# A change to a kernel

A Trainium2 kernel in raw Bass for eight cores. Each change is traced through the code before it is run; then its result is given, and at the end why.

## The inputs

From the reference program:

~~~python
kernel_name = 'mk_sandwich_d1_jaxref_1024_a1d1f6'
def setup_inputs(seed: int = 0):
    np.random.seed(seed)
    _w = jnp.asarray
    def _L0_attn_setup():
        import math
        import jax, jax.numpy as jnp
        import numpy as np
        B, T, E, H, L = (2, 2048, 1024, 16, 1024)
        key = jax.random.key(seed)
        ks = jax.random.split(key, 11)
        w = lambda k, shape: jax.random.normal(k, shape, jnp.float32) * 0.02
        return {'x': jax.random.normal(ks[0], (B, T, E), jnp.float32), 'Wq': w(ks[1], (E, E)), 'bq': jnp.zeros((E,), jnp.float32), 'Wk': w(ks[2], (E, E)), 'bk': jnp.zeros((E,), jnp.float32), 'Wv': w(ks[3], (E, E)), 'bv': jnp.zeros((E,), jnp.float32), 'Wl': w(ks[4], (E, L)), 'bl': jnp.zeros((L,), jnp.float32), 'Wo': w(ks[5], (L, E)), 'bo': jnp.zeros((E,), jnp.float32)}
    _L0_attn_in = _L0_attn_setup()
    def _L0_ffn_setup():
        import jax, jax.numpy as jnp
        import numpy as np
        B, S, D = (8, 4096, 1024)
        E, R, K = (6, 16, 2)
        key = jax.random.key(seed)
        ks = jax.random.split(key, 9)
        sc = 0.02
        return {'x': jax.random.normal(ks[0], (B, S, D), jnp.float32), 'base_W': jax.random.normal(ks[1], (D, D), jnp.float32) * sc, 'base_b': jax.random.normal(ks[2], (D,), jnp.float32) * sc, 'shared_A': jax.random.normal(ks[3], (R, D), jnp.float32) * sc, 'shared_B': jax.random.normal(ks[4], (D, R), jnp.float32) * sc, 'routed_A': jax.random.normal(ks[5], (E, R, D), jnp.float32) * sc, 'routed_B': jax.random.normal(ks[6], (E, D, R), jnp.float32) * sc, 'router_W': jax.random.normal(ks[7], (E, D), jnp.float32) * sc, 'router_b': jax.random.normal(ks[8], (E,), jnp.float32) * sc}
    _L0_ffn_in = _L0_ffn_setup()
    _d = {
        "L0_attn_x": _L0_attn_in["x"],
        "L0_attn_Wq": _L0_attn_in["Wq"],
        "L0_attn_bq": _L0_attn_in["bq"],
        "L0_attn_Wk": _L0_attn_in["Wk"],
        "L0_attn_bk": _L0_attn_in["bk"],
        "L0_attn_Wv": _L0_attn_in["Wv"],
        "L0_attn_bv": _L0_attn_in["bv"],
        "L0_attn_Wl": _L0_attn_in["Wl"],
        "L0_attn_bl": _L0_attn_in["bl"],
        "L0_attn_Wo": _L0_attn_in["Wo"],
        "L0_attn_bo": _L0_attn_in["bo"],
        "L0_ffn_base_W": _L0_ffn_in["base_W"],
        "L0_ffn_base_b": _L0_ffn_in["base_b"],
        "L0_ffn_shared_A": _L0_ffn_in["shared_A"],
        "L0_ffn_shared_B": _L0_ffn_in["shared_B"],
        "L0_ffn_routed_A": _L0_ffn_in["routed_A"],
        "L0_ffn_routed_B": _L0_ffn_in["routed_B"],
        "L0_ffn_router_W": _L0_ffn_in["router_W"],
        "L0_ffn_router_b": _L0_ffn_in["router_b"],
    }
    _x0 = _d["L0_attn_x"]
    _d["L0_attn_x"] = jax.random.normal(jax.random.fold_in(jax.random.key(seed), 1), (16, 2048, 1024), dtype=_x0.dtype)
    del _x0
    return _d
~~~

## The kernel

This version passes the check below. Parts that the changes do not touch are left out, as marked.

~~~python
import numpy as np
import ml_dtypes
from contextlib import ExitStack
import concourse.bass as bass
import concourse.mybir as mybir
from concourse.bass_utils import run_bass_kernel_spmd
F32 = mybir.dt.float32
BF16 = mybir.dt.bfloat16
U32 = mybir.dt.uint32
AF = mybir.ActivationFunctionType
ALU = mybir.AluOpType
NSEQ = 2
T = 2048
D = 1024
NCH = 8
SLT = 512
EPS = 1e-5
SHIFT = 3.0
VJ = 16 * 130
NA = 118
NT = NSEQ * 16
NSTEP = NSEQ * 8 * 8 * 8
NM = NSTEP // 2
NU = 120
PARTS = {"q": 8, "k": 8, "v0": 8, "v1": 8, "fv": 8, "bo": 8, "z": 8, "y": 9, "h": 1,
         "fb": 1, "ti": 1, "tu": 1, "t3": 1, "th": 1}
SMALL = ("h", "ti", "tu", "t3", "th")
def where(g):
    if g < 8 * NU:
        u, s = divmod(g, 8)
        if u < 64:
            return u, s, s == 7, 0, u % 8, u // 8, None
        return u, s, s == 7, 1, (u - 64) // 8, u % 8, None
    u, s = divmod(g - 8 * NU, 4)
    return NU + u, s, s == 3, 1, 7, u % 8, u // 8
def score_end(seq, tq, j):
    return 8 * ((j * 8 + tq) if seq == 0 else (64 + tq * 8 + j)) + 8
class Plan:
    def __init__(self):
        self.steps = []
        self.at, self.fills = {}, [0] * 8
        self.ring, self.rn = list(range(8)), 0
        self.front, self.tail, self.evn = True, False, 0
        self.tail_groups = set()
        self.ev = {}
        self.m = 0
        self.due, self.mark = {}, {}
        self.xn, self.xfree, self.xslot = 0, [None] * 6, {}
        self.xcount = [0] * 6
        self.ln_no, self.xn_slot, self.xn_wait, self.xn_free = {}, {}, {}, [None] * 4
        self.rs_no, self.rs = {}, 0
        self.kqn, self.kqslot, self.kqcount = 0, {}, [0] * 4
# ... lines 53 to 58 left out
        self.filler = []
        self.build()
    def next_bank(self, big):
        if len(self.ring) == 2 and not big:
            return self.ring[self.rn % 2]
        b = self.ring[self.rn % len(self.ring)]
        self.rn += 1
        return b
    def take(self, key, b):
        self.fills[b] += 1
        self.at[key] = (b, self.fills[b])
        if self.tail:
            self.tail_groups.add(key)
    def evict_engine(self):
        if not self.front:
            return "V"
        self.evn += 1
        return "V" if self.evn % 2 else "S"
    def later(self, dm, st):
        if self.tail:
            self.emit(st)
        else:
            self.due.setdefault(self.m + dm, []).append(st)
    def tick(self):
        for st in self.due.pop(self.m, []):
            self.emit(st)
    def past(self, name, dm):
        return lambda: self.tail or name in self.mark and self.m >= self.mark[name] + dm
    def take_x(self, key, last):
        slot = self.xn % (6 if self.front else 3)
        self.xn += 1
        self.xcount[slot] += 1
        self.xslot[key] = (slot, self.xcount[slot], self.xfree[slot])
        self.xfree[slot] = last
    def rstd(self, kind, n):
        self.rs += 1
        self.rs_no[kind, n] = self.rs
    def emit(self, st):
        kind = st[0]
        if kind in PARTS:
            key, part = st[:-1], st[-1]
            if part == 0:
                self.take(key, self.next_bank(kind not in SMALL))
            self.steps.append(st)
            if part == PARTS[kind] - 1:
                self.group_end(key)
            return
        if kind == "px":
            self.take_x(st[1:], ("xn", st[1:]))
        elif kind == "ln":
            n = len(self.ln_no)
            self.ln_no[st[1:]] = n
            xs = n % (4 if self.front else 2)
            self.xn_slot[st[1:]] = xs
            self.xn_wait[st[1:]] = self.xn_free[xs]
            self.rstd("a", n)
        elif kind == "gexp":
            self.mark["e", st[1]] = self.m
        elif kind == "ln3":
            self.mark["x", st[1]] = self.m
            self.rstd("x", st[1])
        elif kind == "ga":
            self.mark["ga", st[1]] = self.m
            self.gates += 4
        elif kind == "gb":
            self.mark["gb", st[1]] = self.m
            self.gates += 4
        elif kind == "ffn0":
            self.gates += 4
        elif kind == "lu":
            self.mark["l", st[1]] = self.m
        elif kind == "ust":
            u = st[1]
            self.u_done.setdefault(u % 8, []).append(self.m)
        self.steps.append(st)
# ... lines 134 to 181 left out
    def kq_slot(self, key):
        s = self.kqn % 4
        self.kqn += 1
        self.kqcount[s] += 1
        self.kqslot[key] = (s, self.kqcount[s])
    def parts(self, *key):
        cost = {"h": 8 * NA / 512.0}.get(key[0], 1.0)
        return [(cost, key + (i,), None) for i in range(PARTS[key[0]])]
    def run(self, pieces):
        for _, st, _ in pieces:
            self.emit(st)
    def add(self, st, cost=0.0, ready=None):
        self.filler.append((cost, st, ready))
    @staticmethod
    def held(group, ready):
        return [(group[0][0], group[0][1], ready)] + group[1:]
    @staticmethod
    def within(group, item, at=4):
        return group[:at] + [item] + group[at:]
    def in1_ln(self, t):
        out = [(0.0, ("ln", 1, t), None)]
        if t + 3 < 16:
            out.append((0.0, ("px", 1, t + 3), None))
        return out
    def build(self):
        self.build_front()
        self.build_first_half()
        self.build_second_half()
        self.build_stream()
        self.build_last()
    def build_front(self):
        emit = self.emit
        def ln0(t):
            if t < 16:
                emit(("ln", 0, t))
                if t + 6 < 16:
                    emit(("px", 0, t + 6))
        def tile0(t):
            ln0(t + 2)
            emit(("ti", 0, t, 0))
        for t in range(6):
            emit(("px", 0, t))
        emit(("ones0",))
        for h in range(2):
            for i in range(NCH):
                self.take(("fk", h, i), i)
            for i in range(NCH):
                self.ev["fk", h, i] = self.evict_engine()
            self.steps.append(("fk", h))
        for i in range(2):
            emit(("fb", "k", i, 0))
            ln0(i)
        for g in range(2 * NCH):
            self.run(self.parts("fv", g % NCH, g // NCH))
            if g % 4:
                tile0(3 * (g // 4) + g % 4 - 1)
        for h in range(2):
            emit(("fb", "v", h, 0))
        for sl in range(3):
            self.run(self.parts("k", 0, sl, 0))
            tile0(12 + sl)
        self.run(self.parts("q", 0, 0, 0))
        tile0(15)
        self.run(self.parts("k", 0, 3, 0))
        for sl in range(4):
            self.run(self.parts("v0", sl, 0))
        self.front = False
        self.front_fills = list(self.fills)
    def head_pair(self, j):
        out = []
        for sl in range(4):
            out += self.parts("k", 0, sl, j) if j > 0 else []
            if j == 0:
                out += self.parts("q", 0, sl, 0) if sl > 0 else []
                continue
            if j == 2:
                out += self.within(self.parts("q", 0, sl, j), (2.0, ("ti", 1, sl, 0), None))
                if sl < 2:
                    out += self.in1_ln(sl + 2)
            else:
                out += self.parts("q", 0, sl, j)
            out += self.parts("v0", sl, j)
        return out
    def build_first_half(self):
        ones = []
        for sl in range(4):
# ... lines 268 to 274 left out
            if sl < 3:
                for tt in range(3, -1, -1):
                    t = (sl + 1) * 4 + tt
                    i = len(qs) * (2 * tt + 2) // 9
                    qs[i] = self.within(qs[i], (2.0, ("ti", 1, t, 0), None))
                    i = len(qs) * (2 * tt + 1) // 9 - 1
                    qs.insert(i, self.in1_ln(t))
            ones += qs
            if sl == 2:
                ones.append([(0.0, ("rows",), None)])
        filler = self.filler
        self.need = {}
        self.emit(("fold_end",))
        for t in range(3):
            self.add(("px", 1, t))
        filler += self.head_pair(0)
        hp = self.head_pair(1)
# ... lines 292 to 295 left out
        self.need[1] = len(filler)
# ... lines 297 to 305 left out
        self.n_in = len(filler)
        self.total0 = cost0()
    def u_ready(self, n):
        if n >= NT - 2:
            return ("ul", n) in self.mark and self.m >= self.mark["ul", n] + 1
        p = n // 2
        return p in self.u_done and len(self.u_done[p]) == (8 if n < 16 else 1) and self.m >= self.u_done[p][-1] + 1
    def build_second_half(self):
        filler, add, parts, past, held = self.filler, self.add, self.parts, self.past, self.held
        def u_ready(n):
            return lambda: self.u_ready(n)
# ... lines 317 to 322 left out
        def late(n):
            return n == NT - 4
        def t3_of(n):
            return [(2.0, ("t3", n, 0), past(("x", n), 3))]
        def h_of(n):
            return held(parts("h", n), past(("t", n), 1))
        def th_of(n):
            return [(0.25, ("th", n, 0), past(("gb", n), 1))]
        def y_of(n, h):
            y = parts("y", n, h)
            return y[:8] + held(y[8:], past(("h", n), 1))
        def gates(n, i):
            if i == 0:
                add(("ga", n), 0.0, past(("e", n), 1))
            else:
                add(("gb", n), 0.0, past(("ga", n), 1))
# ... lines 339 to 367 left out
        self.n_mid = len(filler)
# ... lines 369 to 388 left out
        filler += y0[:8] + y1[:8] + th_of(c) + y0[8:] + y1[8:]
    def build_stream(self):
        filler, n_in = self.filler, self.n_in
        self.ring, self.rn = [6, 7], 0
        rate0 = self.total0 / (NM // 2 - 8.0)
        credit = 0.0
        n_all = len(filler)
        part1 = sum(c for c, _, _ in filler[n_in:self.at_late])
        part2 = sum(c for c, _, _ in filler[self.at_late:self.n_mid])
        queued = 0.0
        def rate_of(m):
            if m < NM // 2:
                return rate0
            left = part1 - queued
            if m < NM - 31:
                return min(max(left, 0.0) / (NM - 31.0 - m), 6.0)
            if m < NM - 15:
                return min(max(left + part2, 0.0) / (NM - 15.0 - m), 6.0)
            return 5.5
        for m in range(NM):
            self.m = m
            self.tick()
            while m % 32 == 0 and n_all - len(filler) < (n_in if m == NM // 2 else self.need.get(m // 32, 0)):
                cost, st, _ = filler.pop(0)
                self.emit(st)
                credit -= cost
                if n_all - len(filler) > n_in:
                    queued += cost
            self.steps.append(("qk", 2 * m))
            self.steps.append(("qk", 2 * m + 1))
            rate = rate_of(m)
            credit = min(credit + rate, 1.6 * rate)
            while filler and credit > 0 and (filler[0][2] is None or filler[0][2]()):
                cost, st, _ = filler.pop(0)
                self.emit(st)
                credit -= cost
                if n_all - len(filler) > n_in:
                    queued += cost
            if m > 0:
                self.values(2 * m - 2)
                self.values(2 * m - 1)
        self.values(NSTEP - 2)
        self.values(NSTEP - 1)
        for m in range(NM, NM + 3):
            self.m = m
            self.tick()
    def values(self, g):
        u, s, end, seq, tq, j, half = where(g)
        self.steps.append(("pv", g))
        if not end:
            return
        if seq == 0:
            self.later(1, ("ust", u))
            if tq == 7:
                self.whole_pairs.add(j)
                self.steps.append(("kv", j, tuple(self.k_store.get(j, [])), tuple(self.v_store.get(j, []))))
        elif j == 7 and half is not None:
            self.mark["ul", NT - 2 + half] = self.m
        elif j == 7:
            self.steps.append(("usb", 8 + tq))
            self.u_done[8 + tq] = [self.m]
            if tq % 2 == 1 and tq // 2 + 2 < 4:
                self.later(2, ("ldq", tq // 2 + 2))
    def build_last(self):
        self.tail = True
        self.ring, self.rn = list(range(8)), 0
        filler, emit, parts = self.filler, self.emit, self.parts
        c, d = NT - 2, NT - 1
        def drain(keep, units=1e9):
            while len(filler) > keep and units > 0:
                cost, st, _ = filler.pop(0)
                emit(st)
                units -= cost
# ... lines 462 to 484 left out
def build_nc():
    nc = bass.Bass("TRN2", target_bir_lowering=False, detect_race_conditions=False)
    dx = nc.dram_tensor("x", [NSEQ, T, D], F32, kind="ExternalInput").ap()
    dw = {n: nc.dram_tensor(n, [D, D], F32, kind="ExternalInput").ap()
          for n in ("wq", "wkT", "wvT", "wl", "wo", "bwT")}
    dastk = nc.dram_tensor("astk", [D, NA], F32, kind="ExternalInput").ap()
    dbstk = nc.dram_tensor("bstk", [112, D], F32, kind="ExternalInput").ap()
    dbcols = nc.dram_tensor("bcols", [128, 32], F32, kind="ExternalInput").ap()
    drows = nc.dram_tensor("rows", [2, D], F32, kind="ExternalInput").ap()
    dsm = nc.dram_tensor("small", [128, 16], F32, kind="ExternalInput").ap()
    didb = nc.dram_tensor("identbf", [128, 128], BF16, kind="ExternalInput").ap()
    dout = nc.dram_tensor("out", [NSEQ, T, D], F32, kind="ExternalOutput").ap()
    q_scr = nc.dram_tensor("q_scr", [4, 128, NCH, SLT], BF16, kind="Internal").ap()
    k_scr = nc.dram_tensor("k_scr", [NCH, 128, T], BF16, kind="Internal").ap()
    u_scr = nc.dram_tensor("u_scr", [NSEQ, 16, 128, D], BF16, kind="Internal").ap()
    v_scr = nc.dram_tensor("v_scr", [NCH, 128, 16, 130], BF16, kind="Internal").ap()
    P = Plan()
    with ExitStack() as ctx:
        base = (nc.sbuf_base + 31) // 32 * 32
        ctx.enter_context(nc.sbuf_tensor("slab", [128, 212480], mybir.dt.uint8))
        def place(name, off, shape, dt):
            return nc.alloc_sbuf_tensor_at(name, [128] + shape, dt, offset=base + off)
# ... lines 507 to 515 left out
        X1 = 147968
        wl_sb = place("wl_sb", X1, [NCH, D], BF16)
        q0_sb = [place("q0_sb%d" % i, 164352 + 4096 * i, [T], BF16) for i in range(2)]
        p_sb = [place("p_sb%d" % i, 172544 + 2048 * i, [1024], BF16) for i in range(4)]
        xst = [place("xst%d" % i, 180736 + 4096 * i, [D], F32) for i in range(3)]
        xn = [place("xn%d" % i, 193024 + 2048 * i, [D], BF16) for i in range(2)]
        xst += [place("xst%d" % (3 + i), 168448 + 4096 * i, [D], F32) for i in range(3)]
# ... lines 523 to 542 left out
        def sm(name, shape, dt):
            off = tail["off"]
            size = int(np.prod(shape)) * (2 if dt == BF16 else 4)
            tail["off"] = off + (size + 31) // 32 * 32
            assert tail["off"] <= 212480
            return place(name, off, shape, dt)
# ... lines 549 to 556 left out
        st = {k: [sm("st%s%d" % (k, i), [14], F32) for i in range(4)] for k in "axzy"}
# ... lines 558 to 562 left out
        gt = [sm("gt%d" % i, [48], F32) for i in range(2)]
        gi = [sm("gi%d" % i, [8], U32) for i in range(2)]
        rbias, iota, chalf = small[:, 0:6], small[:, 6:12], small[:, 12:13]
        sc = [ctx.enter_context(nc.psum_tensor("sc%d" % i, [128, 1024], F32)) for i in range(2)]
        av = [ctx.enter_context(nc.psum_tensor("av%d" % i, [128, 512], F32)) for i in range(2)]
        fb = [ctx.enter_context(nc.psum_tensor("fb%d" % i, [128, 512], F32)) for i in range(2)]
        def bank(i):
            if i < 4:
                return sc[i // 2][:, (i % 2) * 512:(i % 2 + 1) * 512]
            return av[i - 4][:] if i < 6 else fb[i - 6][:]
        def ps(key):
            return bank(P.at[key][0])
        def psb(key):
            return ps(key).bitcast(BF16)
        def new(name):
            return ctx.enter_context(nc.semaphore(name))
        full = [new("full%d" % i) for i in range(8)]
        empt = [new("empty%d" % i) for i in range(8)]
        def filled(key):
            b, n = P.at[key]
            return full[b], n
        def emptied(key):
            b, n = P.at[key]
            return empt[b], n
        scores, exps, values, norms, recips = (new(n) for n in ("scores", "exps", "values", "norms", "recips"))
# ... lines 588 to 607 left out
        FRONT_END = ("fb", "v", 1)
# ... lines 609 to 611 left out
        def xfm_of(seq, sl):
            return sl if seq == 0 else 4 + sl % 2
        def wsrc(name, lo=0, hi=D):
            return dw[name].rearrange("(k p) o -> p k o", p=128)[:, :, lo:hi]
        def tile_of(n):
            return n // 16, n % 16
        def xn_done(seq, t):
            n = P.ln_no[seq, t]
            return (xn0_ok, n + 1) if n < 16 else (xn1_ok, n - 15)
        def v_quads(stored):
            return [stored[i:i + 4] for i in range(0, len(stored), 4)]
        block = ctx.enter_context(nc.Block())
        @block.tensor
        def _(t):
            def wait_bank(key):
                b, n = P.at[key]
                if n > 1:
                    t.wait_ge(empt[b], n - 1)
                if key in P.tail_groups and b in (4, 5):
                    t.wait_ge(norms, NU + 11 + b)
            def one(key, i, n, cols, lhs, rhs):
                r = t.matmul(ps(key)[:, 0:cols], lhs, rhs, start=(i == 0), stop=(i == n - 1))
                if i == n - 1:
                    r.then_inc(full[P.at[key][0]], 1)
            def transposes(key, src):
                pb = psb(key)
                for c in range(NCH):
                    r = t.transpose(pb[:, c * 128:(c + 1) * 128], src[:, c * 128:(c + 1) * 128], identb[:])
                r.then_inc(full[P.at[key][0]], 1)
            t.wait_ge(q_const, 48)
            for step in P.steps:
                kind, key = step[0], step[:-1]
                if kind == "qk":
                    g = step[1]
                    u, s, _, seq, tq, j, half = where(g)
                    slot = g % 2
                    qa = (q0_sb[j % 2][:, tq * 256:(tq + 1) * 256] if seq == 0 else
                          q_sb[(tq // 2) % 2][:, j, (tq % 2) * 256:(tq % 2 + 1) * 256])
                    n, w = (2, 256) if half is None else (4, 128)
# ... lines 651 to 656 left out
                    if seq == 1 and tq == 0 and s == 0:
                        if j in P.k_store:
                            t.wait_ge(q_kl[j], 16 * len(P.k_store[j]))
                        for kk in P.k_direct.get(j, []):
                            t.wait_ge(*emptied(kk))
                    if seq == 1 and tq % 2 == 0 and j == 0 and s == 0:
                        t.wait_ge(q_ql[(tq // 2) % 2], 16 * (tq // 4 + 1))
                    if g >= 2:
                        t.wait_ge(exps, g - 1)
                    else:
                        t.wait_ge(empt[2 * slot], P.front_fills[2 * slot])
                        t.wait_ge(empt[2 * slot + 1], P.front_fills[2 * slot + 1])
                    for ci in range(n):
                        c = n * s + ci
# ... lines 671 to 676 left out
                elif kind == "pv":
                    g = step[1]
                    u, s, end, seq, tq, j, half = where(g)
                    n, w, nq = (2, 256, 2) if half is None else (4, 128, 1)
                    if g >= NSTEP - 2:
                        t.wait_ge(exps, g + 1)
                    if seq == 0 and tq == 0 and s % 2 == 0:
                        t.wait_ge(*emptied(("v0", s // 2, j)))
                    if seq == 1 and tq == 0 and s == 0:
                        if j in P.v_store:
                            t.wait_ge(q_vl[j], 16 * len(v_quads(P.v_store[j])))
                        for kk in P.v_direct.get(j, [])[-2:]:
                            t.wait_ge(*emptied(kk))
                    if s == 0 and u >= 2:
                        t.wait_ge(norms, u - 1)
                    elif s == 0:
                        t.wait_ge(empt[4 + u], P.front_fills[4 + u])
                    for ci in range(n):
                        c = n * s + ci
                        for h in range(2):
                            for qh in range(nq):
                                o = (qh * 2 + h) * 65
                                p0 = h * 512 + ci * w + qh * 128
                                r = t.matmul(av[u % 2][:, o:o + 65], p_sb[g % 4][:, p0:p0 + 128],
                                             v_sb[:, j, c * 130 + h * 65:c * 130 + (h + 1) * 65],
                                             start=(s == 0 and h == 0 and ci == 0 and qh == 0),
                                             stop=(end and ci == n - 1), skip_group_check=True)
                    r.then_inc(values, 1)
                elif kind == "fk":
                    h = step[1]
                    for k in range(NCH):
                        t.wait_ge(q_row[h * NCH + k], 16 * ROW2[h])
                        for i in range(NCH):
                            if k == 0 and h == 1:
                                t.wait_ge(empt[i], 1)
                            r = t.matmul(bank(i), wkT_sb[:, k, i * 128:(i + 1) * 128],
                                         wl_sb[:, k, h * 512:(h + 1) * 512], start=(k == 0), stop=(k == NCH - 1))
# ... lines 714 to 740 left out
                elif kind == "k":
                    _, seq, sl, mo, k = step
                    if k == 0:
                        if seq == 0 and mo == 0:
                            for tt in range(4):
                                t.wait_ge(*emptied(("ti", 0, 4 * sl + tt)))
                        if (seq, sl, mo) == (0, 0, 0):
                            for i in range(NCH):
# ... lines 749 to 751 left out
                elif kind == "q":
                    _, seq, sl, mo, k = step
                    if k == 0:
                        if seq == 1 and mo == 0:
                            for tt in range(4):
                                t.wait_ge(*emptied(("ti", 1, 4 * sl + tt)))
                        if seq == 0 and sl == 0 and mo == 0:
                            t.wait_ge(q_wq0, 16)
# ... lines 760 to 843 left out
        def _(v):
            gate = {"n": 0}
            def gate_step(r):
                r.then_inc(gate_v, 1)
                gate["n"] += 1
            def gate_wait():
                v.wait_ge(gate_v, gate["n"])
            def leave(key, out, in_):
                v.wait_ge(*filled(key))
                v.tensor_copy(out, in_).then_inc(empt[P.at[key][0]], 1)
            def biased(key, out, col, scale):
                v.wait_ge(*filled(key))
                v.tensor_scalar(out, ps(key), col, scale, ALU.add, ALU.mult).then_inc(empt[P.at[key][0]], 1)
            def stats(kind, n, half, src):
                r = v.bn_stats(st[kind][n % 4][:, 6 * half:6 * half + 6], src)
                if half == 1:
                    r.then_inc(stat[kind], 1)
                    v.wait_ge(stat[kind], n + 1)
                    v.bn_aggr(st[kind][n % 4][:, 12:14], st[kind][n % 4][:, 0:12]).then_inc(aggr[kind], 1)
            v.wait_ge(q_const, 48)
            for step in P.steps:
                kind, key = step[0], step[:-1]
                last = kind in PARTS and step[-1] == PARTS[kind] - 1
                if kind == "pv":
                    g = step[1]
                    u, s, end, seq, tq, j, half = where(g)
                    if not end:
                        continue
                    nq = 2 if half is None else 1
                    a4 = av[u % 2][:, 0:130 * nq].rearrange("p (a c) -> p a c", c=65)
                    r2 = rT[u % 2][:, 0:2 * nq]
                    i0 = av[u % 2][:, 0:130 * nq].rearrange("p (q h c) -> p q h c", q=nq, h=2)[:, :, :, 0:64]
                    i1 = r2.rearrange("p (q h) -> p q h", q=nq).unsqueeze(3).to_broadcast([128, nq, 2, 64])
                    v.wait_ge(values, g + 1)
                    v.reciprocal(r2.unsqueeze(2), a4[:, :, 64:65]).then_inc(recips, 1)
                    if seq == 0:
                        o = u0[u % 4][:]
# ... lines 881 to 892 left out
                    v.wait_ge(recips, u + 1)
                    v.tensor_tensor(o, i0, i1, ALU.mult).then_inc(norms, 1)
                elif kind == "fk":
                    h = step[1]
# ... lines 897 to 899 left out
                elif kind == "fb":
# ... lines 901 to 903 left out
                    v.tensor_tensor(bklc[:, o:o + 4], ps(key)[:, 0:4], bcols[:, 24 + 4 * h:28 + 4 * h],
                                    ALU.add).then_inc(empt[P.at[key][0]], 1)
                elif kind == "fv" and last and P.ev[key] == "V":
                    _, i, h, _ = step
                    leave(key, wvl_sb[:, i, h * 512:(h + 1) * 512], ps(key))
                elif kind == "ln":
# ... lines 910 to 912 left out
                    if n >= 4:
                        back = n - 4
                        v.wait_ge(*((xn0_ok, back + 1) if back < 16 else (xn1_ok, back - 15)))
                    v.wait_ge(q_x[slot], 16 * count)
                    stats("a", n, 0, xst[slot][:, 0:512])
                    stats("a", n, 1, xst[slot][:, 512:1024])
# ... lines 919 to 924 left out
                elif kind == "k" and last and step[1] == 0 and P.ev[key] == "V":
                    _, _, sl, mo, _ = step
                    if sl == 0 and mo == 0:
                        v.wait_ge(*emptied(("fb", "k", 1)))
                    biased(key, k_sb[:, mo, sl * SLT:(sl + 1) * SLT], bklc[:, mo:mo + 1], 1.0)
                elif kind == "k" and last and step[1] == 1:
# ... lines 931 to 1083 left out
                elif kind == "y" and last:
# ... lines 1085 to 1089 left out
                    v.tensor_tensor(o, ps(key), bb_t[:, h * 512:(h + 1) * 512],
                                    ALU.add).then_inc(empt[P.at[key][0]], 1)
                    v.wait_ge(*emptied(key))
                    stats("y", n, h, o)
# ... lines 1094 to 1099 left out
        def _(a):
            def leave(key, out, in_):
                a.wait_ge(*filled(key))
                a.activation(out, in_, AF.Copy).then_inc(empt[P.at[key][0]], 1)
            def halves(kind, n, buf, done):
                for i in range(2):
                    o = buf[:, i * 512:(i + 1) * 512]
                    a.wait_ge(rstd, 3 * P.rs_no[kind, n])
                    a.activation(o, o, AF.Identity, bias=rs[kind][n % 4][:, 2:3],
                                 scale=rs[kind][n % 4][:, 1:2]).then_inc(done, 1)
            for step in P.steps:
                kind, key = step[0], step[:-1]
                last = kind in PARTS and step[-1] == PARTS[kind] - 1
                if kind == "qk":
                    g = step[1]
                    a.wait_ge(scores, g + 1)
                    a.activation(p_sb[g % 4][:], sc[g % 2][:], AF.Exp, bias=-SHIFT, scale=1.0).then_inc(exps, 1)
                elif kind == "fk":
                    h = step[1]
                    for i in range(NCH):
# ... lines 1120 to 1124 left out
                elif kind == "ln" and step[1] == 0:
# ... lines 1126 to 1130 left out
                    a.activation(xn[P.xn_slot[seq, tt]][:], xst[slot][:], AF.Identity, bias=rs["a"][n % 4][:, 2:3],
                                 scale=rs["a"][n % 4][:, 1:2]).then_inc(xn0_ok, 1)
                elif kind == "ti" and P.ev[key] == "S":
                    _, seq, tt, _ = step
                    leave(key, xfm[tt // 4][:, :, (tt % 4) * 128:(tt % 4 + 1) * 128],
                          psb(key).rearrange("p (c t) -> p c t", c=NCH))
                elif kind == "k" and last and step[1] == 0 and P.ev[key] == "S":
                    _, _, sl, mo, _ = step
                    a.wait_ge(*emptied(("fb", "k", mo // 4)))
                    a.wait_ge(*filled(key))
                    a.activation(k_sb[:, mo, sl * SLT:(sl + 1) * SLT], ps(key), AF.Identity, bias=bklc[:, mo:mo + 1],
                                 scale=1.0).then_inc(empt[P.at[key][0]], 1)
                elif kind == "v0" and last and P.ev[key] == "S":
                    _, sl, j, _ = step
# ... lines 1145 to 1149 left out
                elif kind == "ln3" and step[1] == NT - 1:
# ... lines 1151 to 1153 left out
                    a.activation(xn3[n % 2][:], x2[n % 4][:], AF.Identity, bias=rs["x"][n % 4][:, 2:3],
                                 scale=rs["x"][n % 4][:, 1:2]).then_inc(xn3_last, 1)
                elif kind == "gexp":
                    s = step[1] % 2
# ... lines 1158 to 1163 left out
        def _(g):
            def rstd_of(kind, n):
                s_, r_, c = st[kind][n % 4], rs[kind][n % 4], 3 * P.rs_no[kind, n]
                g.wait_ge(aggr[kind], n + 1)
                g.tensor_scalar(r_[:, 0:1], s_[:, 13:14], EPS, None, ALU.add).then_inc(rstd, 1)
                g.wait_ge(rstd, c - 2)
                g.tensor_tensor(r_[:, 1:2], r_[:, 0:1], chalf, ALU.pow).then_inc(rstd, 1)
                g.wait_ge(rstd, c - 1)
                g.tensor_scalar(r_[:, 2:3], s_[:, 12:13], r_[:, 1:2], -1.0, ALU.mult, ALU.mult).then_inc(rstd, 1)
            def apply(kind, n, out, src, done):
                r_ = rs[kind][n % 4]
                g.wait_ge(rstd, 3 * P.rs_no[kind, n])
                g.tensor_scalar(out, src, r_[:, 1:2], r_[:, 2:3], ALU.mult, ALU.add).then_inc(done, 1)
# ... lines 1177 to 1193 left out
            for step in P.steps:
# ... lines 1195 to 1215 left out
                elif kind == "z" and last and step[2] == 1:
# ... lines 1217 to 1219 left out
                    if n < NT - 1:
                        apply("z", n, x2[n % 4][:], x2[n % 4][:], zapp)
                        g.wait_ge(zapp, n + 1)
                        g.wait_ge(q_x[slot], 16 * count)
                        g.tensor_tensor(x2[n % 4][:], x2[n % 4][:], xst[slot][:], ALU.add).then_inc(zsum, 1)
                elif kind == "ln3":
                    n = step[1]
# ... lines 1227 to 1243 left out
        def _(y):
# ... lines 1245 to 1248 left out
            def load_x(key, seq, tt):
                slot, _, old = P.xslot[key]
                if old is not None and old[0] == "xn":
                    y.wait_ge(*xn_done(*old[1]))
                elif old is not None:
                    y.wait_ge(zsum, old[1] + 1)
                y.dma_start(out=xst[slot][:], in_=dx[seq, tt * 128:(tt + 1) * 128, :]).then_inc(q_x[slot], 16)
            def load_q(sl):
                if sl < 2:
                    y.wait_ge(*filled(X0_LAST))
                else:
                    y.wait_ge(scores, score_end(1, 2 * (sl - 2) + 1, 7))
                for s in range(4):
                    y.wait_ge(q_kq[s], 16 * max(P.kqslot["q", 1, sl, mo][1] for mo in range(NCH)
                                                if P.kqslot["q", 1, sl, mo][0] == s))
                y.dma_start(out=q_sb[sl % 2][:], in_=q_scr[sl]).then_inc(q_ql[sl % 2], 16)
            for step in P.steps:
# ... lines 1266 to 1289 left out
                elif kind == "kv":
                    _, j, ks, vs = step
                    y.wait_ge(values, score_end(0, 7, j))
                    for kk in ks:
                        s, count = P.kqslot[kk]
# ... lines 1295 to 1352 left out
    def f32(a):
        return np.ascontiguousarray(np.asarray(a), dtype=np.float32)
# ... lines 1355 to 1385 left out
def kernel(**inp):
    x, common = _prep(inp)
    nc = build_nc()
    in_maps = [dict(common, x=np.ascontiguousarray(x[2 * c:2 * c + 2]))
               for c in range(8)]
    res = run_bass_kernel_spmd(nc, in_maps, core_ids=list(range(8)))
    out = np.concatenate([r["out"] for r in res.results], axis=0)
    return out.reshape(16, T, D)
~~~

## The check

Each version is built for the chip and then run in the instruction-level simulator with its race detector on. The run must end, and the outputs must be finite and agree with the reference within bounds. A version can fail by a data race, a semaphore race, a deadlock, NaN or inf, wrong values, a read of memory that it has not written, or a refusal by the build. The simulator fills memory that was never written with NaN and refuses most reads of bytes that still belong to an earlier tile. The race detector takes semaphore waits and drains, with what follows from them, as order. Queue order serves between TensorE's matmuls and transposes, except in the row-tile case below; on another engine it does not order a compute instruction's write after an earlier compute instruction's read, whatever the distance. It also counts as data races, when nothing orders them, two engines on one PSUM bank and 32-partition quadrant, reads included; two matmuls from different row tiles of one tiling mode into one bank and quadrant; and two Pool instructions in which different Q7 cores both read or both write the same 16 partitions, the cores being counted from each operand's start partition. A wait on an engine's compute instruction covers its earlier compute instructions. Most reads of SBUF or PSUM bytes last written under another tensor's name are refused, padding included.

## Change 1, to the kernel above

~~~diff
--- before.py
+++ after.py
@@ -20,7 +20,9 @@
 NA = 118
 NT = NSEQ * 16
 NSTEP = NSEQ * 8 * 8 * 8
-NM = NSTEP // 2
+HALF = NSTEP // 2
+NM1 = (HALF + 2) // 3
+NM = NM1 + HALF // 2
 NU = 120
 PARTS = {"q": 8, "k": 8, "v0": 8, "v1": 8, "fv": 8, "bo": 8, "z": 8, "y": 9, "h": 1,
          "fb": 1, "ti": 1, "tu": 1, "t3": 1, "th": 1}
@@ -33,6 +35,10 @@
         return u, s, s == 7, 1, (u - 64) // 8, u % 8, None
     u, s = divmod(g - 8 * NU, 4)
     return NU + u, s, s == 3, 1, 7, u % 8, u // 8
+def slot_of(g):
+    return (g % 3, g - 3) if g < HALF else (g % 2, g - 2)
+def p_of(g):
+    return g % 6 if g < HALF else (g + 2) % 4
 def score_end(seq, tq, j):
     return 8 * ((j * 8 + tq) if seq == 0 else (64 + tq * 8 + j)) + 8
 class Plan:
@@ -41,7 +47,7 @@
         self.at, self.fills = {}, [0] * 8
         self.ring, self.rn = list(range(8)), 0
         self.front, self.tail, self.evn = True, False, 0
-        self.tail_groups = set()
+        self.tail_groups, self.first_six = set(), None
         self.ev = {}
         self.m = 0
         self.due, self.mark = {}, {}
@@ -59,8 +65,8 @@
         self.filler = []
         self.build()
     def next_bank(self, big):
-        if len(self.ring) == 2 and not big:
-            return self.ring[self.rn % 2]
+        if len(self.ring) < 3 and not big:
+            return self.ring[self.rn % len(self.ring)]
         b = self.ring[self.rn % len(self.ring)]
         self.rn += 1
         return b
@@ -69,6 +75,8 @@
         self.at[key] = (b, self.fills[b])
         if self.tail:
             self.tail_groups.add(key)
+        if b == 6 and not self.front and self.first_six is None:
+            self.first_six = key
     def evict_engine(self):
         if not self.front:
             return "V"
@@ -85,7 +93,7 @@
     def past(self, name, dm):
         return lambda: self.tail or name in self.mark and self.m >= self.mark[name] + dm
     def take_x(self, key, last):
-        slot = self.xn % (6 if self.front else 3)
+        slot = self.xn % 6 if self.front else 1 + self.xn % 2 if key[0] != "u" else key[1] % 3
         self.xn += 1
         self.xcount[slot] += 1
         self.xslot[key] = (slot, self.xcount[slot], self.xfree[slot])
@@ -200,8 +208,8 @@
         return group[:at] + [item] + group[at:]
     def in1_ln(self, t):
         out = [(0.0, ("ln", 1, t), None)]
-        if t + 3 < 16:
-            out.append((0.0, ("px", 1, t + 3), None))
+        if t + 2 < 16:
+            out.append((0.0, ("px", 1, t + 2), None))
         return out
     def build(self):
         self.build_front()
@@ -255,7 +263,7 @@
                 out += self.parts("q", 0, sl, 0) if sl > 0 else []
                 continue
             if j == 2:
-                out += self.within(self.parts("q", 0, sl, j), (2.0, ("ti", 1, sl, 0), None))
+                out += self.parts("q", 0, sl, j) + [(2.0, ("ti", 1, sl, 0), None)]
                 if sl < 2:
                     out += self.in1_ln(sl + 2)
             else:
@@ -276,7 +284,7 @@
                 for tt in range(3, -1, -1):
                     t = (sl + 1) * 4 + tt
                     i = len(qs) * (2 * tt + 2) // 9
-                    qs[i] = self.within(qs[i], (2.0, ("ti", 1, t, 0), None))
+                    qs[i] = qs[i] + [(2.0, ("ti", 1, t, 0), None)]
                     i = len(qs) * (2 * tt + 1) // 9 - 1
                     qs.insert(i, self.in1_ln(t))
             ones += qs
@@ -285,7 +293,7 @@
         filler = self.filler
         self.need = {}
         self.emit(("fold_end",))
-        for t in range(3):
+        for t in range(2):
             self.add(("px", 1, t))
         filler += self.head_pair(0)
         hp = self.head_pair(1)
@@ -389,44 +397,76 @@
         filler += y0[:8] + y1[:8] + th_of(c) + y0[8:] + y1[8:]
     def build_stream(self):
         filler, n_in = self.filler, self.n_in
+        n_all = len(filler)
+        def pop():
+            cost, st, _ = filler.pop(0)
+            self.emit(st)
+            return cost
+        def one_group():
+            cost = 0.0
+            while cost == 0.0 and n_all - len(filler) < n_in:
+                cost = pop()
+            while n_all - len(filler) < n_in and filler[0][1][:-1] == self.steps[-1][:-1] and filler[0][1][-1] > 0:
+                cost += pop()
+            return cost
+        self.ring, self.rn = [7], 0
+        rate = self.total0 / (NM1 - 5.0)
+        credit = 0.0
+        behind = False
+        for m in range(NM1):
+            self.m = m
+            self.tick()
+            steps = list(range(3 * m, min(3 * m + 3, HALF)))
+            for g in steps:
+                while g % 64 == 0 and n_all - len(filler) < self.need.get(g // 64, 0):
+                    credit -= pop()
+                    behind = True
+            self.steps += [("qk", g) for g in steps]
+            back = list(range(3 * m - 3, 3 * m)) if m > 0 else []
+            ends = [i for i, g in enumerate(back) if g % 8 == 7]
+            cut = ends[0] + 1 if ends and ends[0] + 1 < len(back) else len(back) if behind else 0
+            credit += rate
+            for g in back[:cut]:
+                self.values(g)
+            if credit > 0:
+                credit -= one_group()
+            for g in back[cut:]:
+                self.values(g)
+            behind = cut == len(back)
+            if credit > 0 and cut < len(back):
+                credit -= one_group()
+                behind = True
         self.ring, self.rn = [6, 7], 0
-        rate0 = self.total0 / (NM // 2 - 8.0)
         credit = 0.0
-        n_all = len(filler)
-        part1 = sum(c for c, _, _ in filler[n_in:self.at_late])
-        part2 = sum(c for c, _, _ in filler[self.at_late:self.n_mid])
+        part1 = sum(c for c, _, _ in filler[n_in - n_all + len(filler):self.at_late - n_all + len(filler)])
+        part2 = sum(c for c, _, _ in filler[self.at_late - n_all + len(filler):self.n_mid - n_all + len(filler)])
         queued = 0.0
         def rate_of(m):
-            if m < NM // 2:
-                return rate0
             left = part1 - queued
             if m < NM - 31:
                 return min(max(left, 0.0) / (NM - 31.0 - m), 6.0)
             if m < NM - 15:
                 return min(max(left + part2, 0.0) / (NM - 15.0 - m), 6.0)
             return 5.5
-        for m in range(NM):
+        for m in range(NM1, NM):
             self.m = m
             self.tick()
-            while m % 32 == 0 and n_all - len(filler) < (n_in if m == NM // 2 else self.need.get(m // 32, 0)):
-                cost, st, _ = filler.pop(0)
-                self.emit(st)
-                credit -= cost
-                if n_all - len(filler) > n_in:
-                    queued += cost
-            self.steps.append(("qk", 2 * m))
-            self.steps.append(("qk", 2 * m + 1))
+            while n_all - len(filler) < n_in:
+                pop()
+            g = HALF + 2 * (m - NM1)
+            self.steps += [("qk", g), ("qk", g + 1)]
+            if m == NM1:
+                self.values(g - 2)
+                self.values(g - 1)
             rate = rate_of(m)
             credit = min(credit + rate, 1.6 * rate)
             while filler and credit > 0 and (filler[0][2] is None or filler[0][2]()):
-                cost, st, _ = filler.pop(0)
-                self.emit(st)
+                cost = pop()
                 credit -= cost
-                if n_all - len(filler) > n_in:
-                    queued += cost
-            if m > 0:
-                self.values(2 * m - 2)
-                self.values(2 * m - 1)
+                queued += cost
+            if m > NM1:
+                self.values(g - 2)
+                self.values(g - 1)
         self.values(NSTEP - 2)
         self.values(NSTEP - 1)
         for m in range(NM, NM + 3):
@@ -516,7 +556,7 @@
         X1 = 147968
         wl_sb = place("wl_sb", X1, [NCH, D], BF16)
         q0_sb = [place("q0_sb%d" % i, 164352 + 4096 * i, [T], BF16) for i in range(2)]
-        p_sb = [place("p_sb%d" % i, 172544 + 2048 * i, [1024], BF16) for i in range(4)]
+        p_sb = [place("p_sb%d" % i, 172544 + 2048 * i, [1024], BF16) for i in range(6)]
         xst = [place("xst%d" % i, 180736 + 4096 * i, [D], F32) for i in range(3)]
         xn = [place("xn%d" % i, 193024 + 2048 * i, [D], BF16) for i in range(2)]
         xst += [place("xst%d" % (3 + i), 168448 + 4096 * i, [D], F32) for i in range(3)]
@@ -563,13 +603,12 @@
         gt = [sm("gt%d" % i, [48], F32) for i in range(2)]
         gi = [sm("gi%d" % i, [8], U32) for i in range(2)]
         rbias, iota, chalf = small[:, 0:6], small[:, 6:12], small[:, 12:13]
-        sc = [ctx.enter_context(nc.psum_tensor("sc%d" % i, [128, 1024], F32)) for i in range(2)]
-        av = [ctx.enter_context(nc.psum_tensor("av%d" % i, [128, 512], F32)) for i in range(2)]
+        sc = [ctx.enter_context(nc.psum_tensor("sc%d" % i, [128, 1024], F32)) for i in range(3)]
         fb = [ctx.enter_context(nc.psum_tensor("fb%d" % i, [128, 512], F32)) for i in range(2)]
         def bank(i):
-            if i < 4:
-                return sc[i // 2][:, (i % 2) * 512:(i % 2 + 1) * 512]
-            return av[i - 4][:] if i < 6 else fb[i - 6][:]
+            return sc[i // 2][:, (i % 2) * 512:(i % 2 + 1) * 512] if i < 6 else fb[i - 6][:]
+        def av_of(u):
+            return bank(6) if u < 64 else bank(4 + u % 2)
         def ps(key):
             return bank(P.at[key][0])
         def psb(key):
@@ -627,6 +666,8 @@
                 b, n = P.at[key]
                 if n > 1:
                     t.wait_ge(empt[b], n - 1)
+                if key == P.first_six:
+                    t.wait_ge(norms, 64)
                 if key in P.tail_groups and b in (4, 5):
                     t.wait_ge(norms, NU + 11 + b)
             def one(key, i, n, cols, lhs, rhs):
@@ -644,7 +685,7 @@
                 if kind == "qk":
                     g = step[1]
                     u, s, _, seq, tq, j, half = where(g)
-                    slot = g % 2
+                    slot, before = slot_of(g)
                     qa = (q0_sb[j % 2][:, tq * 256:(tq + 1) * 256] if seq == 0 else
                           q_sb[(tq // 2) % 2][:, j, (tq % 2) * 256:(tq % 2 + 1) * 256])
                     n, w = (2, 256) if half is None else (4, 128)
@@ -661,8 +702,8 @@
                             t.wait_ge(*emptied(kk))
                     if seq == 1 and tq % 2 == 0 and j == 0 and s == 0:
                         t.wait_ge(q_ql[(tq // 2) % 2], 16 * (tq // 4 + 1))
-                    if g >= 2:
-                        t.wait_ge(exps, g - 1)
+                    if before >= 0:
+                        t.wait_ge(exps, before + 1)
                     else:
                         t.wait_ge(empt[2 * slot], P.front_fills[2 * slot])
                         t.wait_ge(empt[2 * slot + 1], P.front_fills[2 * slot + 1])
@@ -678,7 +719,7 @@
                     g = step[1]
                     u, s, end, seq, tq, j, half = where(g)
                     n, w, nq = (2, 256, 2) if half is None else (4, 128, 1)
-                    if g >= NSTEP - 2:
+                    if g >= NSTEP - 2 or g == HALF - 3:
                         t.wait_ge(exps, g + 1)
                     if seq == 0 and tq == 0 and s % 2 == 0:
                         t.wait_ge(*emptied(("v0", s // 2, j)))
@@ -687,17 +728,17 @@
                             t.wait_ge(q_vl[j], 16 * len(v_quads(P.v_store[j])))
                         for kk in P.v_direct.get(j, [])[-2:]:
                             t.wait_ge(*emptied(kk))
-                    if s == 0 and u >= 2:
-                        t.wait_ge(norms, u - 1)
+                    if s == 0 and u == 0:
+                        t.wait_ge(empt[6], P.front_fills[6])
                     elif s == 0:
-                        t.wait_ge(empt[4 + u], P.front_fills[4 + u])
+                        t.wait_ge(norms, u if u < 64 else u - 1)
                     for ci in range(n):
                         c = n * s + ci
                         for h in range(2):
                             for qh in range(nq):
                                 o = (qh * 2 + h) * 65
                                 p0 = h * 512 + ci * w + qh * 128
-                                r = t.matmul(av[u % 2][:, o:o + 65], p_sb[g % 4][:, p0:p0 + 128],
+                                r = t.matmul(av_of(u)[:, o:o + 65], p_sb[p_of(g)][:, p0:p0 + 128],
                                              v_sb[:, j, c * 130 + h * 65:c * 130 + (h + 1) * 65],
                                              start=(s == 0 and h == 0 and ci == 0 and qh == 0),
                                              stop=(end and ci == n - 1), skip_group_check=True)
@@ -870,9 +911,9 @@
                     if not end:
                         continue
                     nq = 2 if half is None else 1
-                    a4 = av[u % 2][:, 0:130 * nq].rearrange("p (a c) -> p a c", c=65)
+                    a4 = av_of(u)[:, 0:130 * nq].rearrange("p (a c) -> p a c", c=65)
                     r2 = rT[u % 2][:, 0:2 * nq]
-                    i0 = av[u % 2][:, 0:130 * nq].rearrange("p (q h c) -> p q h c", q=nq, h=2)[:, :, :, 0:64]
+                    i0 = av_of(u)[:, 0:130 * nq].rearrange("p (q h c) -> p q h c", q=nq, h=2)[:, :, :, 0:64]
                     i1 = r2.rearrange("p (q h) -> p q h", q=nq).unsqueeze(3).to_broadcast([128, nq, 2, 64])
                     v.wait_ge(values, g + 1)
                     v.reciprocal(r2.unsqueeze(2), a4[:, :, 64:65]).then_inc(recips, 1)
@@ -1113,7 +1154,7 @@
                 if kind == "qk":
                     g = step[1]
                     a.wait_ge(scores, g + 1)
-                    a.activation(p_sb[g % 4][:], sc[g % 2][:], AF.Exp, bias=-SHIFT, scale=1.0).then_inc(exps, 1)
+                    a.activation(p_sb[p_of(g)][:], sc[slot_of(g)[0]][:], AF.Exp, bias=-SHIFT, scale=1.0).then_inc(exps, 1)
                 elif kind == "fk":
                     h = step[1]
                     for i in range(NCH):
@@ -1252,6 +1293,8 @@
                     y.wait_ge(*xn_done(*old[1]))
                 elif old is not None:
                     y.wait_ge(zsum, old[1] + 1)
+                if key[0] == "u":
+                    y.wait_ge(values, HALF - 2)
                 y.dma_start(out=xst[slot][:], in_=dx[seq, tt * 128:(tt + 1) * 128, :]).then_inc(q_x[slot], 16)
             def load_q(sl):
                 if sl < 2:
~~~

### Trace

1. Hunks in order.
   - Constants: HALF=512, NM1=514//3=171, NM=171+256=427. `slot_of` and `p_of` are new.
   - `next_bank` (ring of one) alters bank choice; `take` records `first_six`.
   - `take_x`: seq-1 loads use xst 1 and 2; "u" loads use xst n%3.
   - `in1_ln` and px prefetch depth go from 3 to 2. `ti` moves from inside a group to after it.
   - `build_stream`: two phases, three score steps per trip and then two.
   - `p_sb` grows to 6. PSUM is sc×3, fb×2; `av_of` is bank 6, then banks 4/5.
   - PE waits: `first_six`, exps, g==509, norms. DVE and ACT operands follow. SP: `values >= 510` before "u" loads.

2. PSUM space. sc is 3×1024 fp32 = 6 banks and fb is 2, 8 in all. `bank(4)` and `bank(5)` are the halves of sc[2]; bank 6 is fb[0], bank 7 is fb[1]. The allocation is full but legal. Each `pv` output stays inside 260 columns of one bank.

3. Score slots, first half. g=0,1,2 have before<0 and wait for the front fills of banks 0-1, 2-3, 4-5. g=3 waits exps≥1, meaning exp 0 has left sc[0]. g=300 waits exps≥298, exp 297, and 297%3=0=300%3. The last is 511: slot 1, exps≥509, exp 508, slot 1. Crossing: 512 takes slot 0 and before=510, with 510%3=0; 513 takes slot 1 and before=511, with 511%3=1. Both match the true previous user.

4. Does each first-half `pv` have its probabilities? Trip m issues qk 3m..3m+2 first; qk 3m+2 waits exps≥3m, which covers 3m-1, the newest pv of that trip. The short trip m=170 issues only 510 and 511, so the strongest wait is 509, but pv 509 needs 510. The new `g == HALF - 3` line waits exps≥510. pv 510 and 511 follow qk 513, whose wait is exps≥512.

5. p_sb overwrites. exp g writes g%6, last read by pv g-6. For g=3m..3m+2 those are pv 3m-6..3m-4, issued at trip m-1 ahead of qk g on PE, and exp waits scores≥g+1. At the crossing: 512 maps to 514%4=2, last read by pv 506; 513 maps to 3, pv 507; 514 to 0, pv 510; 515 to 1, pv 511. pv 510 and 511 are issued at m=171, before qk 514 at m=172. Every reader precedes the score whose semaphore gates the writer.

6. Alias p_sb[4], p_sb[5] with xst0. p_sb[4] starts at 172544+8192=180736, which is xst0, and p_sb[5] ends at 184832, xst0's end. Front users of xst0 are tiles 0, 6, 12. Can exp 4 write while tile 12 is read? PE's transpose of tile 12 needs its normalised copy, and qk comes after it on PE, so scores order exp after the ScalarE read; the statistics precede that through aggr and rstd. Seq-1 loads use `1 + self.xn % 2`, never 0. "u" loads wait values≥510, i.e. pv 509, and p_of(508)=4, p_of(509)=5 are the last users. The DMA rewrites the whole of xst0 under its own name, so no stale-name read remains.

7. Prefetch with two slots. xn is 16 after the front, so seq-1 tile 0 takes slot 1, tile 1 slot 2, tile 2 slot 1. `in1_ln(t)` emits ln t and then px t+2, whose `old` is ("xn",(1,t)). Slot t's load is recorded before its ln. ti after ln: in head pair 2, ti sl precedes ln sl+2, so the two xn slots keep order.

8. Bank 6 as the single accumulator. pv u=0 waits the front fills of bank 6; u≥1 waits norms≥u, so DVE has finished u-1. u=64 moves to bank 4 with norms≥63; sc[2]'s last reader was exp 509, already waited for by exps≥512. u=65 uses bank 5 with norms≥64. The rT reuse is covered too. The PSUM rule in the Trainium skill (two engines must not meet on a bank and quadrant, reads included) is kept. `start` is set on one matmul per u and covers only that bank, which holds no other open group.

9. Bank 7 as the only filler bank. Could a small group open inside a large one? `one_group` runs a group on while its next part comes next in the filler, and the printed `within` calls placing ti inside a group are gone. Lines of build_first_half are partly left out, so other insertions are unseen. Group n+1 waits DVE's eviction of n, and DVE walks the same step order.

10. Could leftovers deadlock? Before m=171, `while n_all - len(filler) < n_in: pop()` runs with ring [6,7], ahead of pv 510 and 511. A large group there would take bank 6, wait norms≥64, and norms 64 needs pv 511, later on PE. So whether the input filler is exhausted in phase one decides. Printed groups: k 28, q 31, v0 28 for sequence 0, and apparently 32 each of k, q, v1 for sequence 1, with 16 ti. About 183×8+32=1496 cost in 199 units; rate ≈1496/166=9.0.

11. Capacity with permanent backlog: ends fall at position 1, 0, 2 of a trip, three per eight trips. The two mid-trip ends admit a second group; the others admit one, since `behind` stays true. That is 10 units per 8 trips, ≈213 in 171, above 199. A slice with ti costs about 200 in 28 units: 22.4 trips by capacity against 22.2 by credit, so lag is slight, and slices without ti recover it. The last group goes near trip 166, leaving several trips. Trailing zero-cost steps take no bank. The exact list lies partly in omitted lines; on the count the hazard is not reached.

12. Early deadlines. Pair 0 needs q slices 1, 2, 3 before g=16, 32, 48. Trip 0 has back=[], emits px, px and slice 1's q; trips 1 and 2 can emit the next. Later pairs are forced at g%64==0 through `need`, with g//64 equal to the old m//32. Pace per score step is total/498 against total/496, so evictions of q that wait for an older pair's scores fall about where they did; the overshoot is one group.

13. Second half. m=171: qk 512, 513, then pv 510, 511, then filler; the first bank-6 group waits norms≥64, now earlier on PE. m=172 issues pv 512, 513. The last pv 1022, 1023 keep their exps wait. Deferred `ust` ticks run continuously over m. "u" loads come from filler after n_in, so the SP wait of 510 sits behind nothing PE needs earlier. `part1` and `part2` are re-based on what is left.

14. Weighing. No printed race or unwritten read was found. The riskiest new access is p_sb[4..5] over xst0, closed by `y.wait_ge(values, HALF - 2)`. The remaining danger is step 10's deadlock, which the count puts out of reach, and uses of NM in omitted lines. The forecast is a pass.

Verdict before the run: it passes the check (chance of passing: 80 in 100).

### Result

The version passed the check.

## Why change 1 passed

A near version deadlocked:

~~~text
DeadlockException: Deadlock detected!
simulate(): machine quiescent with 5 timeline(s) still parked — deadlock:
  Core 0: PE waits for DVE, DVE waits for PE.
  Core 0: PE is stuck at I-10284 (EventSemaphore, just before kernel.py:670): norms (Sem119) is 63 and must be >= 64. DVE I-20841 (TensorTensor, kernel.py:931) would add 1, but comes 4 instructions after I-20837, where DVE is stuck; 72 more instructions would add to it.
  Core 0: DVE is stuck at I-20837 (EventSemaphore, just before kernel.py:915): values (Sem118) is 510 and must be >= 512. PE I-10297 (Matmult, kernel.py:737) would add 1, but comes 13 instructions after I-10284, where PE is stuck; 513 more instructions would add to it.
[cut]
~~~

From that version to this one:

~~~diff
--- before.py
+++ after.py
@@ -456,4 +456,7 @@
             g = HALF + 2 * (m - NM1)
             self.steps += [("qk", g), ("qk", g + 1)]
+            if m == NM1:
+                self.values(g - 2)
+                self.values(g - 1)
             rate = rate_of(m)
             credit = min(credit + rate, 1.6 * rate)
@@ -462,6 +465,7 @@
                 credit -= cost
                 queued += cost
-            self.values(g - 2)
-            self.values(g - 1)
+            if m > NM1:
+                self.values(g - 2)
+                self.values(g - 1)
         self.values(NSTEP - 2)
         self.values(NSTEP - 1)
~~~

The tightest place is the handover of bank 6 from the single accumulator of the first half to the filler groups. The first filler group in bank 6 makes TensorE execute `t.wait_ge(norms, 64)`. The 64th increment of `norms` comes from VectorE's normalisation of u=63, which first waits `v.wait_ge(values, g + 1)` with g=511, that is 512. So `pv` 510 and 511 must stand ahead of that filler group in TensorE's stream.

The line that keeps this is `if m == NM1:` followed by `self.values(g - 2)` and `self.values(g - 1)`, placed before the filler loop of trip 171.

The near version emitted these two after the filler. Its message shows the cycle: TensorE parked with `norms` at 63 needing 64, VectorE parked with `values` at 510 needing 512, and the matmul that would add to `values` 13 instructions behind TensorE's own wait. The rule is in the code and the message: each engine runs its stream in order, so a wait must not precede, on the same engine, the work its signal depends on.

The other risk, `p_sb[4]` and `p_sb[5]` over `xst0`, is closed by `1 + self.xn % 2` and `y.wait_ge(values, HALF - 2)`.

On a chip. No chip run of this version is shown, and a pass in the simulator leaves that open.

The trace in hindsight. The forecast was right. Step 13 decided it, placing `pv` 510 and 511 before the filler; step 10 had named the same cycle of waits, there for a leftover input group.

Step 11's count holds under the permanent backlog it assumes: `behind` then stays true, so a trip without a mid-trip end has `cut` equal to `len(back)` and admits one group, which gives 10 units per 8 trips.

Steps 9, 10 and 11 rested on left-out lines of `build_first_half`. The run settles that no leftover group deadlocked.

To carry over. When an accumulator bank is handed to other matmul groups, check that the matmuls whose eviction frees it are issued on TensorE before the first group that waits for that eviction.
